# A change to a kernel

A Trainium2 kernel in Tile for eight cores. Each change is traced through the code before it is run; then its result is given, and at the end why.

## The inputs

From the reference program:

~~~python
kernel_name = 'mk_cond_resid_d2_seqx_r2_10ffca'
_drawn_inputs = setup_float32
def setup_float32(seed: int=0):
    np.random.seed(seed)
    _w = jnp.asarray
    def _rec_inputs():
        import jax
        import jax.numpy as jnp
        _rk = jax.random.key(0)
        x = -7.109e-05 + 0.9999 * jax.random.normal(jax.random.fold_in(_rk, 1), (8, 1024, 512), jnp.float32)
        _lenS = 1024 - jax.random.randint(jax.random.fold_in(_rk, 7), (8,), 0, max(1, 1024 // 4) + 1, jnp.int32)
        _lenS2 = 1024 - jax.random.randint(jax.random.fold_in(_rk, 8), (8,), 0, max(1, 1024 // 4) + 1, jnp.int32)
        cond_1024 = -0.00356592 + 0.997978 * jax.random.normal(jax.random.fold_in(_rk, 11), (8, 512), jnp.float32)
        return (x, cond_1024)
    x, cond_1024 = _rec_inputs()
    def _L0_cond_setup():
        import jax, jax.numpy as jnp
        import numpy as np
        import math
        N, T, D, H = (128, 256, 512, 512)
        key = jax.random.key(0)
        k1, k2, k3, k4 = jax.random.split(key, 4)
        x = jax.random.normal(k1, (N, T, D), dtype=jnp.float32)
        h0 = jax.random.normal(k2, (N, H), dtype=jnp.float32)
        Wx = jax.random.normal(k3, (D, H), dtype=jnp.float32) / math.sqrt(D)
        Wh = jax.random.normal(k4, (H, H), dtype=jnp.float32) / math.sqrt(H)
        b = jnp.zeros((H,), dtype=jnp.float32)
        return {'x': x, 'h0': h0, 'Wx': Wx, 'Wh': Wh, 'b': b}
    _L0_cond_all = _L0_cond_setup()
    _L0_cond_in = {k: v for k, v in _L0_cond_all.items() if k in ('Wx', 'Wh', 'b')}
    del _L0_cond_all
    def _L1_cond_setup():
        import jax, jax.numpy as jnp
        import numpy as np
        N, T, D, H = (128, 256, 512, 512)
        key = jax.random.key(0)
        k1, k2, k3, k4 = jax.random.split(key, 4)
        x = jax.random.normal(k1, (N, T, D), dtype=jnp.float32)
        h0 = jax.random.normal(k2, (N, H), dtype=jnp.float32)
        Wx = jax.random.normal(k3, (D, H), dtype=jnp.float32) / np.sqrt(D)
        Wh = jax.random.normal(k4, (H, H), dtype=jnp.float32) / np.sqrt(H)
        b = jnp.zeros((H,), dtype=jnp.float32)
        return {'x': x, 'h0': h0, 'Wx': Wx, 'Wh': Wh, 'b': b}
    _L1_cond_all = _L1_cond_setup()
    _L1_cond_in = {k: v for k, v in _L1_cond_all.items() if k in ('Wx', 'Wh', 'b')}
    del _L1_cond_all
    return {'x': x, 'cond_1024': cond_1024, 'L0_cond_Wx': _L0_cond_in['Wx'], 'L0_cond_Wh': _L0_cond_in['Wh'], 'L0_cond_b': _L0_cond_in['b'], 'L1_cond_Wx': _L1_cond_in['Wx'], 'L1_cond_Wh': _L1_cond_in['Wh'], 'L1_cond_b': _L1_cond_in['b']}
def setup_float32(seed=0):
    import zlib
    import numpy as np
    out = dict(_drawn_inputs(seed))
    spreads = {'L0_cond_b': (0.0, 0.1), 'L1_cond_b': (0.0, 0.1)}
    factors = {}
    for name, (base, spread) in spreads.items():
        noise = np.random.default_rng([zlib.crc32(name.encode()), seed]).standard_normal(out[name].shape)
        drawn = base * np.exp(spread * noise) if base else spread * noise
        out[name] = jnp.asarray(drawn.astype(out[name].dtype))
    for name, factor in factors.items():
        out[name] = (out[name] * factor).astype(out[name].dtype)
    return out
def setup_inputs():
    return {k: jnp.asarray(v).astype(jnp.bfloat16) for k, v in setup_float32(0).items()}
~~~

## The kernel

This version passes the check below.

~~~python
import concourse.bass as bass
import concourse.tile as tile
from concourse import mybir
from concourse.libnrt import PhysicalAddress, get_dma_mask_from_physical, logical_to_physical_core_id
from concourse.masks import make_identity
BF = mybir.dt.bfloat16
F32 = mybir.dt.float32
AF = mybir.ActivationFunctionType
ALU = mybir.AluOpType
ET = mybir.EngineType
T = 1024
D = 512
K = 4
L = 22
C = (T + L - 1) // L
NP = L // 2
CL = T - (C - 1) * L
WARM = (14, 13)
WARMUPS = 8
TOL = D * 2.0 ** -16
def input_shard_spec():
    return {
        "x": (("core_a", "core_b", "hbm"), None, None),
        "cond_1024": (("core_a", "core_b", "hbm"), None),
    }
def cols(j):
    return C if j < CL else C - 1
def kernel(tc, ins, outs):
    nc = tc.nc
    x = ins["x"][0]
    out = outs[0][:, :, :]
    import contextlib
    st = contextlib.ExitStack()
    with st:
        pool = st.enter_context(tc.sbuf_pool(name="sb", bufs=1))
        wpool = st.enter_context(tc.sbuf_pool(name="warm", bufs=2))
        ps_chain = st.enter_context(tc.psum_pool(name="psc", bufs=1))
        ps_xw = st.enter_context(tc.psum_pool(name="psx", bufs=2))
        ps_tr = st.enter_context(tc.psum_pool(name="pst", bufs=2))
        rows = pool.tile([2 * C, NP, D], BF, name="rows")
        xs = own = [rows[:, i] for i in range(NP)]
        own1 = pool.tile([C, D], BF, name="own1")
        wx = [pool.tile([128, K, D], BF, name=f"wx{l}") for l in range(2)]
        wh = [pool.tile([128, K, D], BF, name=f"wh{l}") for l in range(2)]
        bT = [pool.tile([128, K], BF, name=f"b{l}") for l in range(2)]
        h0T = pool.tile([128, K], BF, name="h0T")
        def load_x(engs, i, m=1):
            n = cols(2 * i)
            for jj in range(2):
                src = bass.AP(x.tensor, x.offset + (2 * i + jj) * D, [[L * D, n], [2 * D, m], [1, D]])
                engs[jj].dma_start(out=rows[jj * C:jj * C + n, i:i + m], in_=src)
        def load_w(eng, t, name, ks=range(K)):
            src = ins[name].rearrange("(k p) h -> p k h", p=128)
            ks = list(ks)
            eng.dma_start(out=t[:, ks[0]:ks[-1] + 1], in_=src[:, ks[0]:ks[-1] + 1])
        seq = [L - WARM[0] + s for s in range(WARM[0])] + list(range(L - WARM[0]))
        pairs = []
        for j in seq:
            if j // 2 not in pairs:
                pairs.append(j // 2)
        warmer = pool.tile([128, 512], BF, name="warmer")
        nc.vector.memset(warmer[:], 0.0)
        load_x([nc.sync, nc.scalar], pairs[0])
        load_w(nc.sync, wx[0], "L0_cond_Wx", [0, 1])
        load_w(nc.scalar, wx[0], "L0_cond_Wx", [2, 3])
        load_x([nc.sync, nc.sync], pairs[1])
        load_w(nc.scalar, wh[0], "L0_cond_Wh")
        with nc.allow_non_contiguous_dma(reason="bias columns"):
            nc.gpsimd.dma_start(out=bT[0][:], in_=ins["L0_cond_b"].rearrange("(k p) -> p k", p=128))
            nc.gpsimd.dma_start(out=h0T[:], in_=ins["cond_1024"][0].rearrange("(k p) -> p k", p=128))
            nc.gpsimd.dma_start(out=bT[1][:], in_=ins["L1_cond_b"].rearrange("(k p) -> p k", p=128))
        ident = pool.tile([128, 128], BF, name="ident")
        make_identity(nc, ident[:])
        nc.vector.memset(rows[:, CL // 2:NP], 0.0)
        for i, m in ((6, 2), (8, 3), (0, 4)):
            load_x([nc.sync, nc.sync], i, m)
        load_w(nc.sync, wx[1], "L1_cond_Wx")
        load_w(nc.sync, wh[1], "L1_cond_Wh")
        xT = [pool.tile([128, K, 2, C], BF, name=f"xT{i}") for i in range(NP)]
        x2T = [pool.tile([128, K, 2, C], BF, name=f"x2T{i}") for i in range(NP)]
        xw = [[pool.tile([128, K, C], F32, name=f"xw{l}_{j}") for j in range(L)] for l in range(2)]
        hT = [[pool.tile([128, K, 2, C], BF, name=f"hT{l}_{i}") for i in range(NP)] for l in range(2)]
        wend = [pool.tile([128, K, C], BF, name=f"wend{l}") for l in range(2)]
        ones = pool.tile([128, 128], BF, name="ones")
        nc.vector.memset(ones[:], 1.0)
        okl = pool.tile([128, 2], F32, name="okl")
        ok_mine = pool.tile([128, 1], F32, name="ok_mine")
        ok_all = pool.tile([128, 8, 1], F32, name="ok_all")
        ok_i = pool.tile([128, 1], mybir.dt.int32, name="ok_i")
        biasF = [pool.tile([128, K], F32, name=f"bF{l}") for l in range(2)]
        big = pool.tile([2 * C, 7, NP, D], BF, name="big")
        chain = [[ps_chain.tile([128, K, 128], F32, name=f"ch{l}{q}")[:, :, 0:C] for q in range(2)] for l in range(2)]
        for n in range(WARMUPS):
            pw = ps_xw.tile([128, 512], F32, name="pw", tag="pxw")
            nc.tensor.matmul(pw[:], lhsT=warmer[:, :128], rhs=warmer[:], start=True, stop=True)
        for l in range(2):
            for q in range(2):
                nc.tensor.matmul(chain[l][q], lhsT=warmer[:, :128], rhs=warmer[:, :K * C].rearrange("p (a b) -> p a b", a=K),
                                 start=True, stop=True, skip_group_check=True)
        for l in range(2):
            nc.vector.tensor_copy(biasF[l][:], bT[l][:])
            nc.vector.tensor_copy(wend[l][:, :, 0:1], h0T[:].unsqueeze(2))
        def transposes(i):
            pt = ps_tr.tile([128, K, 2 * C], BF, name="ptr", tag="pt")
            for m in range(K):
                nc.tensor.transpose(pt[:, m, :], xs[i][:, m * 128:(m + 1) * 128], ident[0:2 * C, 0:2 * C])
            nc.vector.tensor_copy(xT[i][:].rearrange("p k j c -> p k (j c)"), pt[:])
        def xw_unit(l, j):
            src = (xT if l == 0 else x2T)[j // 2]
            p = ps_xw.tile([128, K, 128], F32, name="pxw", tag="pxw")
            for m in range(K):
                for k in range(K):
                    nc.tensor.matmul(p[:, m, 0:C], lhsT=wx[l][:, k, m * 128:(m + 1) * 128],
                                     rhs=src[:, k, j % 2], start=(k == 0), stop=(k == K - 1))
            nc.vector.tensor_tensor(out=xw[l][j][:], in0=p[:, :, 0:C],
                                    in1=biasF[l][:].unsqueeze(2).to_broadcast([128, K, C]), op=ALU.add)
        def out_unit(i):
            p = ps_tr.tile([2 * C, D], F32, name="pout", tag="pt")
            for m in range(K):
                nc.tensor.matmul(p[:, m * 128:(m + 1) * 128], lhsT=x2T[i][:, m].rearrange("p j c -> p (j c)"), rhs=ident[:],
                                 start=True, stop=False)
                nc.tensor.matmul(p[:, m * 128:(m + 1) * 128], lhsT=hT[1][i][:, m].rearrange("p j c -> p (j c)"), rhs=ident[:],
                                 start=False, stop=True)
            nc.vector.tensor_copy(own[i][:], p[:])
        def out_half(jj, dst):
            p = ps_tr.tile([C, D], F32, name="pouth", tag="pt")
            for m in range(K):
                nc.tensor.matmul(p[:, m * 128:(m + 1) * 128], lhsT=x2T[0][:, m, jj], rhs=ident[:], start=True, stop=False)
                nc.tensor.matmul(p[:, m * 128:(m + 1) * 128], lhsT=hT[1][0][:, m, jj], rhs=ident[:], start=False, stop=True)
            nc.vector.tensor_copy(dst, p[:])
        state = {}
        def seed(l, s):
            W = WARM[l]
            q = s % 2
            if s < W:
                j = L - W + s
                nc.vector.tensor_copy(chain[l][q][:, :, 1:C], xw[l][j][:, :, 0:C - 1])
            else:
                nc.vector.tensor_copy(chain[l][q], xw[l][s - W][:])
        def step(l, s):
            W = WARM[l]
            q = s % 2
            warm = s < W
            lo = 1 if warm else 0
            if warm:
                dst = wend[l] if s == W - 1 else wpool.tile([128, K, C], BF, name=f"hw{l}", tag=f"hw{l}")
                dap = dst[:, :, lo:C]
                nxt = lambda k, a: dst[:, k, a:C]
            else:
                j = s - W
                dst = hT[l][j // 2]
                dap = dst[:, :, j % 2, :]
                nxt = lambda k, a: dst[:, k, j % 2, a:C]
            if s == 0:
                nc.scalar.activation(dap, xw[l][L - W][:, :, 0:C - 1], AF.Tanh)
            else:
                prev = state[l]
                for m in range(K):
                    for k in range(K):
                        nc.tensor.matmul(chain[l][q][:, m, lo:C], lhsT=wh[l][:, k, m * 128:(m + 1) * 128],
                                         rhs=prev(k, lo), start=False, stop=(k == K - 1), skip_group_check=True)
                nc.scalar.activation(dap, chain[l][q][:, :, lo:C], AF.Tanh)
            state[l] = nxt
        def check_layer(l):
            d = pool.tile([128, K, C - 1], F32, name=f"d{l}")
            d2 = pool.tile([128, K, C - 1], BF, name=f"dd{l}")
            eng = nc.gpsimd if l == 0 else nc.vector
            eng.tensor_tensor(out=d[:], in0=hT[l][NP - 1][:, :, 1, 0:C - 1], in1=wend[l][:, :, 1:C], op=ALU.subtract)
            eng.tensor_tensor(out=d2[:], in0=d[:], in1=d[:], op=ALU.mult)
            p = ps_tr.tile([128, C - 1], F32, name="pchk", tag="pt")
            for k in range(K):
                nc.tensor.matmul(p[:], lhsT=ones[:], rhs=d2[:, k], start=(k == 0), stop=(k == K - 1))
            le = pool.tile([128, C - 1], F32, name=f"le{l}")
            nc.vector.tensor_scalar(le[:], p[:], TOL, None, op0=ALU.is_le)
            nc.vector.tensor_reduce(out=okl[:, l:l + 1], in_=le[:], axis=mybir.AxisListType.X, op=ALU.min)
        ready = [set(), set()]
        done = [-1, -1]
        seeded = [0, 0]
        have_xT = set()
        def pos(l, s):
            return L - WARM[l] + s if s < WARM[l] else s - WARM[l]
        def seed_ahead(l):
            S = WARM[l] + L
            while done[l] >= 0 and seeded[l] + 1 < S and seeded[l] + 1 <= done[l] + 2:
                s = seeded[l] + 1
                if pos(l, s) not in ready[l]:
                    break
                seed(l, s)
                seeded[l] = s
        def make_unit(l, j):
            if j in ready[l]:
                return
            if l == 0 and j // 2 not in have_xT:
                transposes(j // 2)
                have_xT.add(j // 2)
            xw_unit(l, j)
            ready[l].add(j)
            seed_ahead(l)
        def run_step(l, s):
            assert s == 0 or seeded[l] >= s, (l, s)
            step(l, s)
            done[l] = s
            seed_ahead(l)
        def add_x2(j):
            i, jj = j // 2, j % 2
            nc.vector.tensor_tensor(out=x2T[i][:, :, jj], in0=xT[i][:, :, jj], in1=hT[0][i][:, :, jj], op=ALU.add)
        def l1_units(upto):
            for j in seq[:min(upto, L - 1) + 1]:
                make_unit(0, j)
        S1, S2 = WARM[0] + L, WARM[1] + L
        first2 = L - WARM[1]
        backlog = list(range(first2))
        l1_units(0)
        s2 = 0
        for s in range(S1):
            run_step(0, s)
            l1_units(s + (2 if s == 0 else 3))
            j = s - WARM[0]
            if j < 0:
                continue
            add_x2(j)
            if j - 1 >= first2:
                make_unit(1, j - 1)
            elif len(ready[0]) == L and backlog[0] < j:
                make_unit(1, backlog.pop(0))
            if j - 2 >= first2:
                run_step(1, s2)
                s2 += 1
        make_unit(1, L - 1)
        check_layer(0)
        for s in range(s2, S2):
            run_step(1, s)
            j = s - WARM[1]
            if j == 1:
                out_half(0, own[0][0:C])
            elif j == 2:
                out_half(1, own1[:])
            elif j >= 4 and j % 2 == 0:
                out_unit(j // 2 - 1)
            if s + 3 >= WARM[1] and s + 3 - WARM[1] in backlog:
                b = s + 3 - WARM[1]
                backlog.remove(b)
                make_unit(1, b)
        out_unit(NP - 1)
        check_layer(1)
        nc.vector.tensor_tensor(out=ok_mine[:], in0=okl[:, 0:1], in1=okl[:, 1:2], op=ALU.min)
        def out_rows(j, r):
            return bass.AP(out.tensor, out.offset + (r[0] * T + j) * D, [[L * D, cols(j)], [T * D, len(r)], [1, D]])
        def out_own(i, m, jj):
            return bass.AP(out.tensor, out.offset + (2 * i + jj) * D, [[L * D, cols(2 * i)], [2 * D, m], [1, D]])
        with tc.collective(replica_groups=[list(range(8))], shared_outs=[big[:], ok_all[:]], sems=NP + 2) as cc:
            for arm in tc.SwitchCoreId([ET.Pool, ET.SP], n=512):
                rank = arm.logical % 8
                if rank == 0:
                    cc.wait_entry_barrier(synchronizes=[big[:]])
                    inc = 0
                    for r in range(1, 8):
                        src = logical_to_physical_core_id(arm.logical + r, arm.node_id_4)
                        mask = get_dma_mask_from_physical(src, arm.pa.phys)
                        inc += bin(mask).count("1")
                    nc.sync.dma_start(out=out_own(0, 1, 0), in_=rows[0:C, 0:1])
                    nc.sync.dma_start(out=out_own(0, 1, 1), in_=own1[:].unsqueeze(1))
                    for jj in range(2):
                        src = big[jj * C:(jj + 1) * C, :, 0, :]
                        cc.wait_inc(cc.sems[NP * jj], inc, acquire=[src])
                        nc.sync.dma_start(out=out_rows(jj, range(1, 8)), in_=src)
                    for i0, m in ((1, 2), (3, 3), (6, 2), (8, 2), (10, 1)):
                        for i in range(i0, i0 + m):
                            n = cols(2 * i)
                            if m == 1:
                                for jj in range(2):
                                    nc.sync.dma_start(out=out_own(i, 1, jj), in_=rows[jj * C:jj * C + n, i:i + 1])
                            cc.wait_inc(cc.sems[i], inc, acquire=[big[:, :, i, :]])
                            for jj in range(2):
                                nc.sync.dma_start(out=out_rows(2 * i + jj, range(1, 8)), in_=big[jj * C:jj * C + n, :, i, :])
                        if m > 1:
                            for jj in range(2):
                                nc.sync.dma_start(out=out_own(i0, m, jj), in_=rows[jj * C:jj * C + n, i0:i0 + m])
                else:
                    dst = logical_to_physical_core_id(arm.logical - rank, arm.node_id_4)
                    pa = PhysicalAddress.from_phys(dst, arm.node_id_4)
                    mask = get_dma_mask_from_physical(arm.pa.phys, dst)
                    for jj in range(2):
                        cc.remote_dma(big[jj * C:(jj + 1) * C, rank - 1, 0, :], own[0][0:C] if jj == 0 else own1[:],
                                      remote_sem=cc.sems[NP * jj], pid=pa.pnc, routing_id=pa.rid, dma_engine_mask=mask)
                    for i in range(1, NP):
                        cc.remote_dma(big[:, rank - 1, i, :], own[i][:], remote_sem=cc.sems[i], pid=pa.pnc,
                                      routing_id=pa.rid, dma_engine_mask=mask)
            inc = cc.remote_dma_broadcast_einops(ok_all[:], ok_mine[:], remote_sem=cc.sems[NP + 1], repeat="R p f -> S p R f")
            cc.wait_inc(cc.sems[NP + 1], inc, acquire=[ok_all[:]])
        okm = pool.tile([128, 1], F32, name="okm")
        nc.vector.tensor_reduce(out=okm[:], in_=ok_all[:, :, 0], axis=mybir.AxisListType.X, op=ALU.min)
        nc.vector.tensor_copy(ok_i[:], okm[:])
        ok = nc.values_load(ok_i[0:1, 0:1], min_val=0, max_val=1)
        with tc.If(ok == 0):
            hb = [pool.tile([128, K], BF, name=f"hb{n}") for n in range(2)]
            pre = pool.tile([128, K], F32, name="pre")
            fb = pool.tile([2 * C, 8, D], BF, name="fb")
            for l in range(2):
                if l == 1:
                    for j in range(L):
                        add_x2(j)
                        xw_unit(1, j)
                nc.vector.tensor_copy(hb[0][:], h0T[:])
                with tc.For_i(0, C, 1) as c:
                    for j in range(L):
                        p = ps_tr.tile([128, K], F32, name="pseq", tag="pt")
                        for m in range(K):
                            for k in range(K):
                                nc.tensor.matmul(p[:, m:m + 1], lhsT=wh[l][:, k, m * 128:(m + 1) * 128],
                                                 rhs=hb[j % 2][:, k:k + 1], start=(k == 0), stop=(k == K - 1))
                        nc.vector.tensor_tensor(out=pre[:].unsqueeze(2), in0=p[:].unsqueeze(2),
                                                in1=xw[l][j][:, :, bass.ds(c, 1)], op=ALU.add)
                        nc.scalar.activation(hb[1 - j % 2][:], pre[:], AF.Tanh)
                        nc.vector.tensor_copy(hT[l][j // 2][:, :, j % 2, bass.ds(c, 1)], hb[1 - j % 2][:].unsqueeze(2))
            for i in range(NP):
                out_unit(i)
                with tc.collective(replica_groups=[list(range(8))], shared_outs=[fb[:]], sems=1) as cf:
                    inc = cf.remote_dma_broadcast_einops(fb[:], own[i][:], remote_sem=cf.sems[0], repeat="R p f -> S p R f")
                    cf.wait_inc(cf.sems[0], inc, acquire=[fb[:]])
                for jj in range(2):
                    nc.sync.dma_start(out=out_rows(2 * i + jj, range(8)), in_=fb[jj * C:jj * C + cols(2 * i)])
~~~

## The check

Each version is built for the chip and then run in the instruction-level simulator with its race detector on. The run must end, and the outputs must be finite and agree with the reference within bounds. A version can fail by a data race, a semaphore race, a deadlock, NaN or inf, wrong values, a read of memory that it has not written, or a refusal by the build. The simulator fills memory that was never written with NaN and refuses most reads of bytes that still belong to an earlier tile. Tile gives a tile its slot at its first write; tiles of one tag take their slots in the order in which the code first writes them, while other ready work may be reordered; a deadlock over slots is found when the kernel is built.

## Change 1, to the kernel above

~~~diff
--- before.py
+++ after.py
@@ -16,7 +16,7 @@
 NP = L // 2
 CL = T - (C - 1) * L
 WARM = (14, 13)
-WARMUPS = 8
+WARMUPS = 6
 TOL = D * 2.0 ** -16
 def input_shard_spec():
     return {
@@ -39,7 +39,7 @@
         ps_tr = st.enter_context(tc.psum_pool(name="pst", bufs=2))
         rows = pool.tile([2 * C, NP, D], BF, name="rows")
         xs = own = [rows[:, i] for i in range(NP)]
-        own1 = pool.tile([C, D], BF, name="own1")
+        own1 = [pool.tile([C, D], BF, name=f"own1_{i}") for i in range(2)]
         wx = [pool.tile([128, K, D], BF, name=f"wx{l}") for l in range(2)]
         wh = [pool.tile([128, K, D], BF, name=f"wh{l}") for l in range(2)]
         bT = [pool.tile([128, K], BF, name=f"b{l}") for l in range(2)]
@@ -59,7 +59,12 @@
             if j // 2 not in pairs:
                 pairs.append(j // 2)
         warmer = pool.tile([128, 512], BF, name="warmer")
+        ident = pool.tile([128, 128], BF, name="ident")
+        ones = pool.tile([128, 128], BF, name="ones")
         nc.vector.memset(warmer[:], 0.0)
+        nc.vector.memset(rows[:, CL // 2:NP], 0.0)
+        nc.vector.memset(ones[:], 1.0)
+        make_identity(nc, ident[:])
         load_x([nc.sync, nc.scalar], pairs[0])
         load_w(nc.sync, wx[0], "L0_cond_Wx", [0, 1])
         load_w(nc.scalar, wx[0], "L0_cond_Wx", [2, 3])
@@ -69,10 +74,7 @@
             nc.gpsimd.dma_start(out=bT[0][:], in_=ins["L0_cond_b"].rearrange("(k p) -> p k", p=128))
             nc.gpsimd.dma_start(out=h0T[:], in_=ins["cond_1024"][0].rearrange("(k p) -> p k", p=128))
             nc.gpsimd.dma_start(out=bT[1][:], in_=ins["L1_cond_b"].rearrange("(k p) -> p k", p=128))
-        ident = pool.tile([128, 128], BF, name="ident")
-        make_identity(nc, ident[:])
-        nc.vector.memset(rows[:, CL // 2:NP], 0.0)
-        for i, m in ((6, 2), (8, 3), (0, 4)):
+        for i, m in ((6, 1), (7, 1), (8, 3), (0, 4)):
             load_x([nc.sync, nc.sync], i, m)
         load_w(nc.sync, wx[1], "L1_cond_Wx")
         load_w(nc.sync, wh[1], "L1_cond_Wh")
@@ -81,30 +83,25 @@
         xw = [[pool.tile([128, K, C], F32, name=f"xw{l}_{j}") for j in range(L)] for l in range(2)]
         hT = [[pool.tile([128, K, 2, C], BF, name=f"hT{l}_{i}") for i in range(NP)] for l in range(2)]
         wend = [pool.tile([128, K, C], BF, name=f"wend{l}") for l in range(2)]
-        ones = pool.tile([128, 128], BF, name="ones")
-        nc.vector.memset(ones[:], 1.0)
         okl = pool.tile([128, 2], F32, name="okl")
         ok_mine = pool.tile([128, 1], F32, name="ok_mine")
         ok_all = pool.tile([128, 8, 1], F32, name="ok_all")
         ok_i = pool.tile([128, 1], mybir.dt.int32, name="ok_i")
-        biasF = [pool.tile([128, K], F32, name=f"bF{l}") for l in range(2)]
         big = pool.tile([2 * C, 7, NP, D], BF, name="big")
         chain = [[ps_chain.tile([128, K, 128], F32, name=f"ch{l}{q}")[:, :, 0:C] for q in range(2)] for l in range(2)]
-        for n in range(WARMUPS):
-            pw = ps_xw.tile([128, 512], F32, name="pw", tag="pxw")
-            nc.tensor.matmul(pw[:], lhsT=warmer[:, :128], rhs=warmer[:], start=True, stop=True)
-        for l in range(2):
-            for q in range(2):
-                nc.tensor.matmul(chain[l][q], lhsT=warmer[:, :128], rhs=warmer[:, :K * C].rearrange("p (a b) -> p a b", a=K),
-                                 start=True, stop=True, skip_group_check=True)
-        for l in range(2):
-            nc.vector.tensor_copy(biasF[l][:], bT[l][:])
-            nc.vector.tensor_copy(wend[l][:, :, 0:1], h0T[:].unsqueeze(2))
-        def transposes(i):
-            pt = ps_tr.tile([128, K, 2 * C], BF, name="ptr", tag="pt")
-            for m in range(K):
+        def busy(n):
+            for _ in range(n):
+                pw = ps_xw.tile([128, 512], F32, name="pw", tag="pxw")
+                nc.tensor.matmul(pw[:], lhsT=warmer[:, :128], rhs=warmer[:], start=True, stop=True)
+        pts = {}
+        def transposes(i, half):
+            if half == 0:
+                pts[i] = ps_tr.tile([128, K, 2 * C], BF, name="ptr", tag="pt")
+            pt = pts[i]
+            for m in (2 * half, 2 * half + 1):
                 nc.tensor.transpose(pt[:, m, :], xs[i][:, m * 128:(m + 1) * 128], ident[0:2 * C, 0:2 * C])
-            nc.vector.tensor_copy(xT[i][:].rearrange("p k j c -> p k (j c)"), pt[:])
+            if half == 1:
+                nc.vector.tensor_copy(xT[i][:].rearrange("p k j c -> p k (j c)"), pt[:])
         def xw_unit(l, j):
             src = (xT if l == 0 else x2T)[j // 2]
             p = ps_xw.tile([128, K, 128], F32, name="pxw", tag="pxw")
@@ -113,21 +110,21 @@
                     nc.tensor.matmul(p[:, m, 0:C], lhsT=wx[l][:, k, m * 128:(m + 1) * 128],
                                      rhs=src[:, k, j % 2], start=(k == 0), stop=(k == K - 1))
             nc.vector.tensor_tensor(out=xw[l][j][:], in0=p[:, :, 0:C],
-                                    in1=biasF[l][:].unsqueeze(2).to_broadcast([128, K, C]), op=ALU.add)
-        def out_unit(i):
-            p = ps_tr.tile([2 * C, D], F32, name="pout", tag="pt")
+                                    in1=bT[l][:].unsqueeze(2).to_broadcast([128, K, C]), op=ALU.add)
+        def out_x(i, jj=None):
+            p = ps_tr.tile([128, D], F32, name="pout", tag="pt")
+            p = p[0:2 * C] if jj is None else p[0:C]
             for m in range(K):
-                nc.tensor.matmul(p[:, m * 128:(m + 1) * 128], lhsT=x2T[i][:, m].rearrange("p j c -> p (j c)"), rhs=ident[:],
-                                 start=True, stop=False)
-                nc.tensor.matmul(p[:, m * 128:(m + 1) * 128], lhsT=hT[1][i][:, m].rearrange("p j c -> p (j c)"), rhs=ident[:],
-                                 start=False, stop=True)
-            nc.vector.tensor_copy(own[i][:], p[:])
-        def out_half(jj, dst):
-            p = ps_tr.tile([C, D], F32, name="pouth", tag="pt")
+                lhsT = x2T[i][:, m].rearrange("p j c -> p (j c)") if jj is None else x2T[i][:, m, jj]
+                nc.tensor.matmul(p[:, m * 128:(m + 1) * 128], lhsT=lhsT, rhs=ident[:], start=(m == 0), stop=False,
+                                 skip_group_check=True)
+            return p
+        def out_h(p, i, dst, jj=None):
             for m in range(K):
-                nc.tensor.matmul(p[:, m * 128:(m + 1) * 128], lhsT=x2T[0][:, m, jj], rhs=ident[:], start=True, stop=False)
-                nc.tensor.matmul(p[:, m * 128:(m + 1) * 128], lhsT=hT[1][0][:, m, jj], rhs=ident[:], start=False, stop=True)
-            nc.vector.tensor_copy(dst, p[:])
+                lhsT = hT[1][i][:, m].rearrange("p j c -> p (j c)") if jj is None else hT[1][i][:, m, jj]
+                nc.tensor.matmul(p[:, m * 128:(m + 1) * 128], lhsT=lhsT, rhs=ident[:], start=False, stop=(m == K - 1),
+                                 skip_group_check=True)
+            nc.vector.tensor_copy(dst, p)
         state = {}
         def seed(l, s):
             W = WARM[l]
@@ -173,82 +170,93 @@
             le = pool.tile([128, C - 1], F32, name=f"le{l}")
             nc.vector.tensor_scalar(le[:], p[:], TOL, None, op0=ALU.is_le)
             nc.vector.tensor_reduce(out=okl[:, l:l + 1], in_=le[:], axis=mybir.AxisListType.X, op=ALU.min)
-        ready = [set(), set()]
-        done = [-1, -1]
-        seeded = [0, 0]
-        have_xT = set()
         def pos(l, s):
             return L - WARM[l] + s if s < WARM[l] else s - WARM[l]
-        def seed_ahead(l):
-            S = WARM[l] + L
-            while done[l] >= 0 and seeded[l] + 1 < S and seeded[l] + 1 <= done[l] + 2:
-                s = seeded[l] + 1
-                if pos(l, s) not in ready[l]:
-                    break
-                seed(l, s)
-                seeded[l] = s
-        def make_unit(l, j):
-            if j in ready[l]:
-                return
-            if l == 0 and j // 2 not in have_xT:
-                transposes(j // 2)
-                have_xT.add(j // 2)
-            xw_unit(l, j)
-            ready[l].add(j)
-            seed_ahead(l)
-        def run_step(l, s):
-            assert s == 0 or seeded[l] >= s, (l, s)
-            step(l, s)
-            done[l] = s
-            seed_ahead(l)
         def add_x2(j):
             i, jj = j // 2, j % 2
             nc.vector.tensor_tensor(out=x2T[i][:, :, jj], in0=xT[i][:, :, jj], in1=hT[0][i][:, :, jj], op=ALU.add)
-        def l1_units(upto):
-            for j in seq[:min(upto, L - 1) + 1]:
-                make_unit(0, j)
         S1, S2 = WARM[0] + L, WARM[1] + L
         first2 = L - WARM[1]
-        backlog = list(range(first2))
-        l1_units(0)
-        s2 = 0
-        for s in range(S1):
-            run_step(0, s)
-            l1_units(s + (2 if s == 0 else 3))
-            j = s - WARM[0]
-            if j < 0:
-                continue
-            add_x2(j)
-            if j - 1 >= first2:
-                make_unit(1, j - 1)
-            elif len(ready[0]) == L and backlog[0] < j:
-                make_unit(1, backlog.pop(0))
-            if j - 2 >= first2:
-                run_step(1, s2)
-                s2 += 1
-        make_unit(1, L - 1)
-        check_layer(0)
-        for s in range(s2, S2):
-            run_step(1, s)
-            j = s - WARM[1]
-            if j == 1:
-                out_half(0, own[0][0:C])
-            elif j == 2:
-                out_half(1, own1[:])
-            elif j >= 4 and j % 2 == 0:
-                out_unit(j // 2 - 1)
-            if s + 3 >= WARM[1] and s + 3 - WARM[1] in backlog:
-                b = s + 3 - WARM[1]
-                backlog.remove(b)
-                make_unit(1, b)
-        out_unit(NP - 1)
-        check_layer(1)
-        nc.vector.tensor_tensor(out=ok_mine[:], in0=okl[:, 0:1], in1=okl[:, 1:2], op=ALU.min)
+        with tc.manual_schedule(engines={ET.PE, ET.Activation, ET.DVE}):
+            busy(WARMUPS)
+            transposes(pairs[0], 0)
+            transposes(pairs[0], 1)
+            for l in range(2):
+                for q in range(2):
+                    nc.tensor.matmul(chain[l][q], lhsT=warmer[:, :128], start=True, stop=True, skip_group_check=True,
+                                     rhs=warmer[:, :K * C].rearrange("p (a b) -> p a b", a=K))
+            busy(1)
+            xw_unit(0, seq[0])
+            step(0, 0)
+            xw_unit(0, seq[1])
+            seed(0, 1)
+            transposes(pairs[1], 0)
+            transposes(pairs[1], 1)
+            busy(1)
+            xw_unit(0, seq[2])
+            seed(0, 2)
+            s2 = 0
+            backlog = 0
+            for s in range(1, S1):
+                j = s - WARM[0]
+                step(0, s)
+                if s + 2 < L:
+                    xw_unit(0, seq[s + 2])
+                if j - 1 >= first2:
+                    xw_unit(1, j - 1)
+                elif s + 2 >= L:
+                    xw_unit(1, backlog)
+                    backlog += 1
+                if j >= 0:
+                    add_x2(j)
+                if j - 1 > first2:
+                    seed(1, j - 1 - first2)
+                if s + 2 < S1:
+                    seed(0, s + 2)
+                if s == 1:
+                    transposes(pairs[2], 0)
+                    transposes(pairs[2], 1)
+                elif (s + 4) // 2 < NP:
+                    transposes(pairs[(s + 4) // 2], s % 2)
+                if s == 4:
+                    for l in range(2):
+                        nc.vector.tensor_copy(wend[l][:, :, 0:1], h0T[:].unsqueeze(2))
+                if j - 2 >= first2:
+                    step(1, s2)
+                    s2 += 1
+            xw_unit(1, L - 1)
+            step(1, s2)
+            seed(1, s2 + 1)
+            seed(1, s2 + 2)
+            xw_unit(1, backlog)
+            backlog += 1
+            check_layer(0)
+            po = {}
+            for s in range(s2 + 1, S2):
+                j = s - WARM[1]
+                step(1, s)
+                if s + 2 < S2:
+                    seed(1, s + 2)
+                if 1 <= j <= 4:
+                    i, jj = (j - 1) // 2, (j - 1) % 2
+                    out_h(po.pop(j - 1), i, own[i][0:C] if jj == 0 else own1[i][:], jj)
+                elif j >= 6 and j % 2 == 0:
+                    out_h(po.pop(j - 2), j // 2 - 1, own[j // 2 - 1])
+                if 0 <= j <= 3:
+                    po[j] = out_x(j // 2, j % 2)
+                elif j >= 5 and j % 2 == 1:
+                    po[j - 1] = out_x(j // 2)
+                if backlog < first2 and (j <= 0 or j >= 5):
+                    xw_unit(1, backlog)
+                    backlog += 1
+            out_h(po.pop(L - 2), NP - 1, own[NP - 1])
+            check_layer(1)
+            nc.vector.tensor_tensor(out=ok_mine[:], in0=okl[:, 0:1], in1=okl[:, 1:2], op=ALU.min)
         def out_rows(j, r):
             return bass.AP(out.tensor, out.offset + (r[0] * T + j) * D, [[L * D, cols(j)], [T * D, len(r)], [1, D]])
         def out_own(i, m, jj):
             return bass.AP(out.tensor, out.offset + (2 * i + jj) * D, [[L * D, cols(2 * i)], [2 * D, m], [1, D]])
-        with tc.collective(replica_groups=[list(range(8))], shared_outs=[big[:], ok_all[:]], sems=NP + 2) as cc:
+        with tc.collective(replica_groups=[list(range(8))], shared_outs=[big[:], ok_all[:]], sems=NP + 3) as cc:
             for arm in tc.SwitchCoreId([ET.Pool, ET.SP], n=512):
                 rank = arm.logical % 8
                 if rank == 0:
@@ -258,13 +266,14 @@
                         src = logical_to_physical_core_id(arm.logical + r, arm.node_id_4)
                         mask = get_dma_mask_from_physical(src, arm.pa.phys)
                         inc += bin(mask).count("1")
-                    nc.sync.dma_start(out=out_own(0, 1, 0), in_=rows[0:C, 0:1])
-                    nc.sync.dma_start(out=out_own(0, 1, 1), in_=own1[:].unsqueeze(1))
-                    for jj in range(2):
-                        src = big[jj * C:(jj + 1) * C, :, 0, :]
-                        cc.wait_inc(cc.sems[NP * jj], inc, acquire=[src])
-                        nc.sync.dma_start(out=out_rows(jj, range(1, 8)), in_=src)
-                    for i0, m in ((1, 2), (3, 3), (6, 2), (8, 2), (10, 1)):
+                    for i in range(2):
+                        nc.sync.dma_start(out=out_own(i, 1, 0), in_=rows[0:C, i:i + 1])
+                        nc.sync.dma_start(out=out_own(i, 1, 1), in_=own1[i][:].unsqueeze(1))
+                        for jj in range(2):
+                            src = big[jj * C:(jj + 1) * C, :, i, :]
+                            cc.wait_inc(cc.sems[i + NP * jj], inc, acquire=[src])
+                            nc.sync.dma_start(out=out_rows(2 * i + jj, range(1, 8)), in_=src)
+                    for i0, m in ((2, 2), (4, 2), (6, 2), (8, 2), (10, 1)):
                         for i in range(i0, i0 + m):
                             n = cols(2 * i)
                             if m == 1:
@@ -280,14 +289,15 @@
                     dst = logical_to_physical_core_id(arm.logical - rank, arm.node_id_4)
                     pa = PhysicalAddress.from_phys(dst, arm.node_id_4)
                     mask = get_dma_mask_from_physical(arm.pa.phys, dst)
-                    for jj in range(2):
-                        cc.remote_dma(big[jj * C:(jj + 1) * C, rank - 1, 0, :], own[0][0:C] if jj == 0 else own1[:],
-                                      remote_sem=cc.sems[NP * jj], pid=pa.pnc, routing_id=pa.rid, dma_engine_mask=mask)
-                    for i in range(1, NP):
-                        cc.remote_dma(big[:, rank - 1, i, :], own[i][:], remote_sem=cc.sems[i], pid=pa.pnc,
+                    for i in range(2):
+                        for jj in range(2):
+                            cc.remote_dma(big[jj * C:(jj + 1) * C, rank - 1, i, :], own[i][0:C] if jj == 0 else own1[i][:],
+                                          remote_sem=cc.sems[i + NP * jj], pid=pa.pnc, routing_id=pa.rid, dma_engine_mask=mask)
+                    for i in range(2, NP):
+                        cc.remote_dma(big[:, rank - 1, i, :], own[i], remote_sem=cc.sems[i], pid=pa.pnc,
                                       routing_id=pa.rid, dma_engine_mask=mask)
-            inc = cc.remote_dma_broadcast_einops(ok_all[:], ok_mine[:], remote_sem=cc.sems[NP + 1], repeat="R p f -> S p R f")
-            cc.wait_inc(cc.sems[NP + 1], inc, acquire=[ok_all[:]])
+            inc = cc.remote_dma_broadcast_einops(ok_all[:], ok_mine[:], remote_sem=cc.sems[NP + 2], repeat="R p f -> S p R f")
+            cc.wait_inc(cc.sems[NP + 2], inc, acquire=[ok_all[:]])
         okm = pool.tile([128, 1], F32, name="okm")
         nc.vector.tensor_reduce(out=okm[:], in_=ok_all[:, :, 0], axis=mybir.AxisListType.X, op=ALU.min)
         nc.vector.tensor_copy(ok_i[:], okm[:])
@@ -314,9 +324,9 @@
                         nc.scalar.activation(hb[1 - j % 2][:], pre[:], AF.Tanh)
                         nc.vector.tensor_copy(hT[l][j // 2][:, :, j % 2, bass.ds(c, 1)], hb[1 - j % 2][:].unsqueeze(2))
             for i in range(NP):
-                out_unit(i)
+                out_h(out_x(i), i, own[i])
                 with tc.collective(replica_groups=[list(range(8))], shared_outs=[fb[:]], sems=1) as cf:
-                    inc = cf.remote_dma_broadcast_einops(fb[:], own[i][:], remote_sem=cf.sems[0], repeat="R p f -> S p R f")
+                    inc = cf.remote_dma_broadcast_einops(fb[:], own[i], remote_sem=cf.sems[0], repeat="R p f -> S p R f")
                     cf.wait_inc(cf.sems[0], inc, acquire=[fb[:]])
                 for jj in range(2):
                     nc.sync.dma_start(out=out_rows(2 * i + jj, range(8)), in_=fb[jj * C:jj * C + cols(2 * i)])
~~~

### Trace

1. The diff, hunk by hunk.
 - `WARMUPS` goes from 8 to 6.
 - `own1` becomes two tiles of [47, 512].
 - `ident`, `ones` and the memset of `rows[:, 6:11]` move ahead of the loads.
 - The load of pairs 6 and 7 is split in two.
 - `biasF` is dropped; `busy(n)` uses tag "pxw".
 - `transposes` is cut into halves that share one "pt" tile through `pts`.
 - `xw_unit` reads `bT[l]` directly.
 - `out_unit` and `out_half` become `out_x`, which opens a "pt" tile, and `out_h`, which adds and copies out.
 - The readiness tracker (`ready`, `seeded`, `make_unit`, `seed_ahead`, the assert in `run_step`) is removed. A hand-written order under `tc.manual_schedule` for PE, Activation and DVE replaces it.
 - The collective takes NP + 3 = 14 semaphores, and pair 1 is also sent by halves.
 - The fallback calls `out_h(out_x(i), i, own[i])`.

2. Constants. C = 1045 // 22 = 47, CL = 1024 - 46*22 = 12, NP = 11, 2C = 94. `seq` = 8..21, 0..7 and `pairs` = 4,5,6,7,8,9,10,0,1,2,3. S1 = 36, S2 = 35, first2 = 9.

3. Does the moved memset overwrite loaded rows? It covers pairs 6 to 10 and is written before every load. Pairs 4 and 5 have 2i below 12, so all 47 rows per half are loaded. Pairs 6, 7 and 8..10 are loaded after the memset in code, which Tile keeps as write after write. Closed.

4. Operands. `bT[l]` is a bf16 SBUF tile broadcast as in1, beside one PSUM input; VectorE converts on load and may take one PSUM tensor. The DMA into `bT` precedes the read in code. Legal.

5. PSUM. Four chain banks, two "pxw" and two "pt" make eight. `out_x` starts only on m = 0. That `start` clears the bits of the whole bank for the written quadrants, so m = 1..3 overwrite clear columns, and `out_h` then adds to set bits. The Trainium skill's PSUM page describes this idiom, with `first_mm` only on the first matmul of the bank. The quadrants written are the same for every m. Closed.

6. Transposes against layer-0 units. At s = 1 pair index 2 is done whole. At s = 2 and 3, index (s+4)//2 = 3 gets halves 0 and 1, and at s = 16 and 17 index 10. The unit at s takes `seq[s + 2]`: s = 2 reads index 2, s = 4 reads index 3, s = 18 reads index 10. Each source is complete a trip earlier. Both halves write the same tile before its copy, so "pt" does not stall.

7. Layer-0 seeds. `seed(0, s + 2)` follows `xw_unit(0, seq[s + 2])` in the trip. For s + 2 = 22..35 the position is 8..21, built earlier. The parity q alternates, and the step that frees a bank precedes the seed two ahead. Closed.

8. Layer-1 seeds inside the first loop. At s = 25, j = 11: `xw_unit(1, 10)` is followed by `seed(1, 1)`, whose position is 9 + 1 = 10. At s = 35, j = 21: `xw_unit(1, 20)` and `seed(1, 11)`, position 20. Steps 0..10 run at s = 25..35, so s2 = 11. After the loop come `xw_unit(1, 21)`, `step(1, 11)`, `seed(1, 12)` at position 21 and `seed(1, 13)` at position 0. These are in order.

9. Which backlog units exist by then? The branch `elif s + 2 >= L` first holds at s = 20, and `if j - 1 >= first2` takes over at s = 24 (j = 10). So s = 20, 21, 22, 23 build units 0, 1, 2, 3 and backlog = 4. Their `x2T` halves were added at s = 14..17. The line after the loop builds unit 4, so backlog = 5.

10. The second loop runs s = 12..34. Does each `seed(1, s + 2)` find its unit? For s + 2 >= 13 it executes `nc.vector.tensor_copy(chain[l][q], xw[l][s - W][:])`, which reads `xw[1][j + 2]`. The unit is built at the end of the trip, under `if backlog < first2 and (j <= 0 or j >= 5)`.
 - s = 12, j = -1: seed reads unit 1; unit 5 is built.
 - s = 13, j = 0: seed reads unit 2; unit 6 is built.
 - j = 1..4: seeds read units 3, 4, 5, 6; nothing is built. backlog = 7.
 - s = 18, j = 5: `seed(1, 20)` reads `xw[1][7]`. Only after that, in the same trip, does `xw_unit(1, 7)` run.
 - s = 19, j = 6: `seed(1, 21)` reads `xw[1][8]`, and `xw_unit(1, 8)` again comes later.

11. Could another line have written `xw[1][7]`? The first loop's other branch builds `xw_unit(1, j - 1)` for 9..20 and the line after it builds 21. The fallback's `xw_unit(1, j)` comes after the whole schedule. Each `xw` tile has its own name in a pool with bufs=1, so no earlier tile's values stand in. The deleted `seed_ahead` stopped with `if pos(l, s) not in ready[l]: break`; nothing in the new code does this. Dependencies follow code order, so the later write of `xw[1][7]` would be placed after the read as write after read, and manual order on DVE keeps the copy first as well. The read therefore precedes any write on every schedule.

12. Output tiles. At j = 1 `po` key 0 is popped, at j = 4 key 3; at j = 6 key 4, which was opened at j = 5; at the end key 20, opened at j = 21. At most one output tile is held from trip to trip against two "pt" slots. `hT[1][2]` is complete at j = 5, before its use at j = 6. No stall appears here.

13. Semaphores. Pairs 0 and 1 use `sems[i + NP * jj]` = 0, 11, 1, 12; pairs 2..10 use their own index; the flag uses 13. All lie below 14, and sender and receiver agree. Pair 1's second half goes from `own1[1]`, written at j = 4. Closed.

14. Weighing. The printed order makes the layer-1 seed of step 20 copy all 4 x 47 columns of `xw[1][7]` before its only producer, with the same for `xw[1][8]`. This is certain and comes before any output leaves the core. If the read were let through, the NaN fill would reach `chain[1][0]` and the outputs, but the unwritten read itself is met first. The forecast is a read of memory never written.

Verdict before the run: it reads memory that it has not written, or goes out of bounds (chance of passing: 4 in 100).

### Result

The version read memory that it had not written, or went out of bounds.

~~~text
concourse.bass_interp.WorkerFailure: Worker process crashed during simulation: 1 (exit code 1), 2 (exit code 1), 3 (exit code 1), 4 (exit code 1), 5 (exit code 1), 6 (exit code 1), 7 (exit code 1), 8 (exit code 1)
Worker 1 raised RuntimeError: Attempt to read data for sbuf tensor xw1_7_200 (id: 70) accessed memory that's uninitialized
(The other workers' errors are in this exception's `raised`, and on stderr.)
~~~

## Trying a fix

Step 10 found it: `xw1_7` in worker 1's message is the tile that `seed(1, 20)` copies at s = 18 before `xw_unit(1, 7)` writes it. Unit 8 is late too. Building from j = 4 puts both one trip ahead of their seeds and keeps the manual order.

~~~diff
--- before.py
+++ after.py
@@ -247,5 +247,5 @@
                 elif j >= 5 and j % 2 == 1:
                     po[j - 1] = out_x(j // 2)
-                if backlog < first2 and (j <= 0 or j >= 5):
+                if backlog < first2 and (j <= 0 or j >= 4):
                     xw_unit(1, backlog)
                     backlog += 1
~~~

Unit 7 is now built at j = 4 and unit 8 at j = 5; their seeds come at j = 5 and j = 6. Both `x2T` halves were added at s = 21 and 22. The "pxw" count does not change, and each such tile ends with its own add. What remains is a fault in the new output halves or the fourteen semaphores that this read hid; steps 12 and 13 find none, so a pass is likely. Chance of passing: 89 in 100.

The patched version passed the check.

The run confirms the cause: with units 7 and 8 built at j = 4 and 5, the unwritten read is gone and no second fault shows in the simulator; the patched version was not run on a chip. The patch cures the fault. It gives up no part of the change and only moves two units one trip earlier. Starting at `j >= 3` would by the code serve as well, but no run tested it.

## Why change 1 failed

The deciding rule comes from the code and the message: the copy in `seed` and the add in `xw_unit` are both on `nc.vector`, the read is written first, so it cannot take data from the later write. Before the change `run_step` asserted the seed, and the second loop made the units still in `backlog` by `s + 3 - WARM[1]`.

A chip would be harmed too: layer 1's steps 20 and 21 would start from whatever those SBUF bytes held (not run).

The trace in hindsight. The forecast was right, and by the real cause. Step 10 decided it by running the second loop with `backlog` beside the seed index; step 9 supplied the starting count. Step 14 says "before its only producer", which is false: the fallback's `xw_unit(1, j)` also writes `xw[1][7]`, as step 11 itself notes; that write comes later still, so the finding stands. Step 14 also says that the copy "comes before any output leaves the core", which the code does not bear out: the halves of pairs 0 and 1 are copied out at j = 1 to 4, before the copy of `xw[1][7]` at j = 5, and nothing printed makes their sends wait for it. Step 11's claim that manual order holds the copy first on DVE rested on the name `tc.manual_schedule`; the message agrees with it. The trace named `xw[1][8]` as a second case; the patched version does not have it. Its pass also settles for the simulator the shared bank, the tags and the semaphores of steps 5, 12 and 13.

To carry over. When a readiness tracker is replaced by a hand-written order, run the producer's counter beside the consumer's index through every trip, above all where a condition skips trips and where both fall in the same trip.
